# A change to a kernel

A Trainium2 kernel in raw Bass. Each change is traced through the code before it is run; then its result is given, and at the end why.

## The inputs

From the reference program:

~~~python
kernel_name = 'mk_hybrid_d1_jaxref_r4_de6e15'
~~~

The reference program's inputs, by name, type and shape:

~~~text
L0_attn_a_x: float32 [8, 512, 256]
L0_attn_a_ln1_g: float32 [256]
L0_attn_a_ln1_b: float32 [256]
L0_attn_a_ln2_g: float32 [256]
L0_attn_a_ln2_b: float32 [256]
L0_attn_a_rms_w: float32 [256]
L0_attn_a_in_proj_w: float32 [256, 512]
L0_attn_a_conv_w: float32 [256, 4]
L0_attn_a_conv_b: float32 [256]
L0_attn_a_x_proj_w: float32 [256, 96]
L0_attn_a_dt_proj_w: float32 [64, 256]
L0_attn_a_dt_proj_b: float32 [256]
L0_attn_a_A_log: float32 [256, 16]
L0_attn_a_D_param: float32 [256]
L0_attn_a_out_proj_w: float32 [256, 256]
L0_attn_a_ffn_w1: float32 [256, 1024]
L0_attn_a_ffn_b1: float32 [1024]
L0_attn_a_ffn_w2: float32 [1024, 256]
L0_attn_a_ffn_b2: float32 [256]
L0_attn_b_w_att_val: float32 [16, 16, 16]
L0_attn_b_wv_w: float32 [256, 256]
L0_attn_b_wv_b: float32 [256]
L0_attn_b_out_w: float32 [256, 256]
L0_attn_b_out_b: float32 [256]
L0_ffn_wf: float32 [256, 256]
L0_ffn_uf: float32 [256, 256]
L0_ffn_bf: float32 [256]
L0_ffn_wi: float32 [256, 256]
L0_ffn_ui: float32 [256, 256]
L0_ffn_bi: float32 [256]
L0_ffn_wc: float32 [256, 256]
L0_ffn_uc: float32 [256, 256]
L0_ffn_bc: float32 [256]
L0_ffn_wo: float32 [256, 256]
L0_ffn_uo: float32 [256, 256]
L0_ffn_bo: float32 [256]
L0_ffn_in_c: float32 [256]
~~~

## The kernel

This version passes the check below. Parts that the changes do not touch are left out, as marked.

~~~python
import numpy as np
import concourse.bass as bass
from concourse import mybir
from contextlib import ExitStack
F32 = mybir.dt.float32
BF16 = mybir.dt.bfloat16
ALU = mybir.AluOpType
ACT = mybir.ActivationFunctionType
AXIS = mybir.AxisListType
P = 128
D = 256
NB, L = 8, 512
NT = L // P
NF = D // P
NS = 16
SG = 4
EB = P // SG
NJ = D // EB
TAPS = 4
# ... lines 20 to 25 left out
EPS = 1e-5
# ... lines 27 to 38 left out
NU = 2 * NB
NSC = HU * NT
class Count:
    def __init__(self, sem):
        self.sem, self.n = sem, 0
    def up(self, ins, by=1):
        ins.then_inc(self.sem, by)
        self.n += by
def first_uses():
# ... lines 48 to 52 left out
    for i in range(-2, NB + 2):
        mid, front, back, gate = (0 <= i + d < NB for d in (1, 2, -1, -2))
        if mid:
            use("act", "xi", i + 1, 2)
        if back:
# ... lines 58 to 62 left out
        if mid:
            use("act", "z", i + 1, 2)
        if back:
            use("act", "bturn", i - 1, 2)
        if mid:
            use("act", "xp", i + 1, 1)
        if back:
            use("act", "ffn", i - 1, 4)
        if mid:
            use("act", "dt", i + 1, 2)
        if back:
# ... lines 74 to 76 left out
        if back:
            use("dve", "ffn_out", i - 1, 2)
        if gate:
            use("dve", "gf", i - 2, 2)
        if front:
            use("act", "fturn", i + 2, 2)
    return place, who
def second_uses():
# ... lines 85 to 88 left out
    for p in range(-4, NU):
        b, odd = p // 2, p % 2
        end, front, gate = 0 <= p - 1 < NU, odd and b + 2 < NB, 0 <= b - 1 < NB
# ... lines 92 to 96 left out
        if front:
# ... lines 98 to 101 left out
        if front:
            use(("q", b + 2, 0), "act")
            use(("q", b + 2, 1), "act")
        if odd and gate:
            for name in ("gc", "gf"):
# ... lines 107 to 127 left out
    use(("gf", last, 1), "act")
# ... lines 129 to 131 left out
def build(nc, t_in, out):
    ctx = ExitStack()
    with ctx:
        sem = lambda name: ctx.enter_context(nc.semaphore(name))
# ... lines 136 to 158 left out
        feat = lambda v: v.rearrange("p (f t) -> p f t", f=NF)
# ... lines 160 to 163 left out
        half_bias, in_c2, conv_half, A_neg = sb("half_bias", 4), sb("in_c2", NF), sb("conv_half", 10), sb("A_neg", NJ * SG)
        c_state = sb("c_state", NF, L)
# ... lines 166 to 169 left out
        f_stats, f_mv, f_neg, f_rs, f_nb = sb("f_stats", NT, 6), sb("f_mv", NT, 2), sb("f_neg", NT), sb("f_rs", 2, NT), sb("f_nb", 2, NT)
        f_sq = sb("f_sq", NT)
        bg_stats, bg_mv, bg_neg, bg_rs, bg_nb = ([sb(f"{n}{i}", *shape) for i in range(2)] for n, shape in (
            ("bg_stats", (NT, 6)), ("bg_mv", (NT, 2)), ("bg_neg", (NT,)), ("bg_rs", (NT,)), ("bg_nb", (NT,))))
        col = lambda name, i=0: vec[:, VEC[name][0] + i:VEC[name][0] + i + 1]
        row = lambda name: rows[:, ROWS.index(name), :]
        over_tiles = lambda r: r.unsqueeze(1).to_broadcast([P, NT, D])
# ... lines 177 to 181 left out
        K0, K1 = (sb1(f"back{i}", NT * D) for i in range(2))
# ... lines 183 to 188 left out
        x_front, xi_pad = sb1("x_front", NT, D), sb1("xi_pad", NF, TAPS - 1 + L)
        sz = [sb1(f"sz{i}", NF, L) for i in range(2)]
        dbc, dd_out = sb1("dbc", L), sb1("dd_out", NF, 2, L)
# ... lines 192 to 197 left out
        T0, T1 = (sb1(f"front{i}", NT * D) for i in range(2))
        mid0, mid1 = (sb1(f"middle{i}", NT * D) for i in range(2))
# ... lines 200 to 231 left out
        w_small, w_mamba, w_ffn, w_gate, w_att = (sem(f"w_{n}") for n in ("small", "mamba", "ffn", "gate", "att"))
        dve_own, act_own, pool_own = sem("dve_own"), sem("act_own"), sem("pool_own")
        set_bias, set_A, exp_A, set_pool, c_init = (sem(n) for n in ("set_bias", "set_A", "exp_A", "set_pool", "c_init"))
        x_in, xh_sent = [sem(f"x_in{i}") for i in range(2)], [sem(f"xh_sent{i}") for i in range(4)]
        x_back_in, xh_back_in = sem("x_back_in"), sem("xh_back_in")
        bc_sent, bc_in = [sem(f"bc_sent{i}") for i in range(2)], [sem(f"bc_in{i}") for i in range(2)]
        dd_sent, dd_in = sem("dd_sent"), [sem(f"dd_in{i}") for i in range(NSLOT)]
# ... lines 239 to 246 stand in the diff
        b_var, b_rstd, h2_ok, xs_ok, n_var, n_rstd, xr_ok, gth_ok, c_new = (sem(n) for n in (
            "b_var", "b_rstd", "h2_ok", "xs_ok", "n_var", "n_rstd", "xr_ok", "gth_ok", "c_new"))
        set_gate, cuo_pe, cuo_ok = sem("set_gate"), sem("cuo_pe"), sem("cuo_ok")
        c2_init, x2_in, xwo_in = sem("c2_init"), [sem(f"x2_in{i}") for i in range(2)], [sem(f"xwo_in{i}") for i in range(2)]
        xc2_ok, th2_ok, x2_ok, a_var, a_rstd, xa_ok, x2b_ok = (sem(n) for n in ("xc2_ok", "th2_ok", "x2_ok", "a_var", "a_rstd", "xa_ok", "x2b_ok"))
        m2_pe, m2_act, m2_dve, cast_ok, sub_ok, v_ok = (sem(n) for n in ("m2_pe", "m2_act", "m2_dve", "cast_ok", "sub_ok", "v_ok"))
# ... lines 253 to 261 left out
        ring = lambda *name: bank(5 + PLACE1[name] % 3)
        def ring_done(e, *name):
            e.wait_ge(r_pe, PLACE1[name] + 1)
# ... lines 265 to 284 left out
        def sp_first(e):
            x_tile = lambda b: t_in["x"][b].rearrange("(t p) d -> p t d", p=P)
            e.dma_start(vec, t_in["vec"]).then_inc(w_small, 16)
            e.dma_start(x_front, x_tile(0)).then_inc(x_in[0], 16)
# ... lines 289 to 302 left out
            def bc_load(b, q):
# ... lines 304 to 306 left out
                src = bc_dram[b % 2].rearrange("(c s q g) t -> s q c (g t)", c=2, s=SG, q=2)
                for c in range(2):
                    e.dma_start(bcb[q][:, c].rearrange("p g t -> p (g t)"),
                                src[:, q, c].unsqueeze(0).to_broadcast([EB, SG, 2 * L])).then_inc(bc_in[q], 16)
            def dd_load(b, j):
# ... lines 312 to 318 left out
                e.dma_start(ddb[n % NSLOT], dd_dram[b % 2][j * EB:(j + 1) * EB].unsqueeze(1)
                            .to_broadcast([EB, SG, 2, L])).then_inc(dd_in[n % NSLOT], 16)
            for i in range(-2, NB + 2):
                s, mid, front, back, gate = (0 <= i + d < NB for d in (0, 1, 2, -1, -2))
# ... lines 323 to 326 left out
                if back:
# ... lines 328 to 338 left out
                if mid:
# ... lines 340 to 351 left out
                if mid:
                    b = i + 1
                    e.wait_ge(du_ok, b + 1)
# ... lines 355 to 358 left out
                    e.dma_start(dd_dram[b % 2].rearrange("(f p) c t -> p f c t", p=P), dd_out).then_inc(dd_sent, 16)
                if front:
# ... lines 361 to 364 left out
                    e.dma_start(rows_of(xh_dram[b % 4]), x_front).then_inc(xh_sent[b % 4], 16)
                    if b + 1 < NB:
                        e.wait_ge(xh_sent[b % 4], 16 * (b // 4 + 1))
                        e.dma_start(x_front, x_tile(b + 1)).then_inc(x_in[(b + 1) % 2], 16)
                    if b == 0:
                        more_weights()
                if mid:
# ... lines 372 to 374 left out
                if back:
                    ring_out(e, "ffn_out", i - 1, 1)
                    e.dma_start(rows_of(x1_dram[i - 1]), x_back).then_inc(x1_sent[(i - 1) % 2], 16)
        def dve_first(e, own):
            e.wait_ge(w_small, 64)
            c0 = VEC["bf"][0]
            e.tensor_scalar(half_bias, vec[:, c0:c0 + 4], 0.5, None, ALU.mult).then_inc(set_bias, 1)
            c1 = VEC["conv_w"][0]
            own.up(e.tensor_scalar(conv_half, vec[:, c1:c1 + 10], 0.5, None, ALU.mult))
            c2 = VEC["in_c"][0]
            e.tensor_scalar(in_c2, vec[:, c2:c2 + NF], 2.0, None, ALU.mult).then_inc(set_bias, 1)
            e.wait_ge(exp_A, 1)
            e.tensor_scalar(A_neg, A_neg, -1.0, None, ALU.mult).then_inc(set_A, 1)
            def moments(src, st, m):
                for t in range(NT):
                    ins = e.bn_stats(st[:, t, :], src[:, t, :])
                own.up(ins)
# ... lines 392 to 426 stand in the diff
                e.wait_ge(conv_ok, 2 * b + 2)
                if b >= 2:
                    ring_done(e, "out", b - 2, 1)
                    e.wait_ge(du_ok, b - 1)
                e.scalar_tensor_tensor(xc[b % 2], dd_out[:, :, 0, :], 1.0, feat(mid0), ALU.add, ALU.mult).then_inc(xc_ok, 1)
            def mid_sz(b):
                e.wait_ge(tanh_ok, 2 * b + 2)
                e.scalar_tensor_tensor(sz[b % 2], dd_out[:, :, 1, :], 1.0, sz[b % 2], ALU.add, ALU.mult).then_inc(sz_ok, 1)
# ... lines 435 to 444 stand in the diff
                h, a = hb[n % NHB], dA[n % 2]
                to = h if u in POOL_HC else a
                e.wait_ge(bx_ok, n + 1)
                for g in range(2):
                    e.wait_ge(dA_ok, 2 * n + g + 1)
                    e.tensor_tensor_scan(to[:, g, :], a[:, g, :], h[:, g, :], 0.0, ALU.mult, ALU.add).then_inc(scan_ok, 1)
                if u not in POOL_HC:
                    e.wait_ge(scan_ok, 2 * n + 2)
                    e.tensor_tensor(h, a, bcb[q][:, 1, :, :], ALU.mult).then_inc(hc_dve, 1)
            def gated(b, f):
                x = xc[b % 2][:, f, :]
                e.wait_ge(sum_pe, 4 * b + 2 * f + 2)
                e.wait_ge(du_ok, b + 1)
                own.up(e.scalar_tensor_tensor(bank(4), x, col("D", f), bank(4), ALU.mult, ALU.add))
                e.wait_ge(own.sem, own.n)
                e.wait_ge(sz_ok, b + 1)
                e.tensor_tensor(x, bank(4), sz[b % 2][:, f, :], ALU.mult).then_inc(yT_ok, 1)
            def back_sum(b):
                e.wait_ge(xh_back_in, 16 * (b + 1))
                for u in range(2):
                    tiles = slice(2 * u, 2 * u + 2)
                    ring_done(e, "out", b, u)
                    e.tensor_tensor(xh_back[:, tiles, :], halves(ring("out", b, u)), xh_back[:, tiles, :], ALU.add).then_inc(r_dve, 1)
            def back_moments(b):
                ring_out(e, "out", b, 1)
                if b > 0:
                    e.wait_ge(h2_ok, b)
                norm_moments(xh_back, 0, b_var)
            def back_new(b):
                e.wait_ge(xs_ok, b + 1)
                for u in range(2):
                    tiles = slice(2 * u, 2 * u + 2)
                    ring_done(e, "ffn_out", b, u)
                    e.tensor_tensor(x_back[:, tiles, :], halves(ring("ffn_out", b, u)), x_back[:, tiles, :], ALU.add).then_inc(r_dve, 1)
# ... lines 479 to 482 left out
            def gate_in(b):
                ring_out(e, "gi", b, 1)
                for f in range(NF):
                    e.wait_ge(gth_ok, 4 * b + f + 1)
                    e.scalar_tensor_tensor(feat(X1)[:, f, :], feat(X1)[:, f, :], 1.0, ring("gc", b, f), ALU.add, ALU.mult).then_inc(r_dve, 1)
            def gate_state(b):
                if b == 0:
# ... lines 490 to 497 stand in the diff
            for i in range(-2, NB + 2):
                s, mid, front, back, gate = (0 <= i + d < NB for d in (0, 1, 2, -1, -2))
                for u in range(NUNIT):
                    if s:
# ... lines 502 to 513 stand in the diff
                        mid_sz(i + 1)
                    if u == 6 and front:
                        front_moments(i + 2)
                    if u == 10 and mid:
                        mid_soft(i + 1)
                    if u == 11 and s:
# ... lines 520 to 527 stand in the diff
                        gate_state(i - 2)
                if i == -1:
                    e.wait_ge(w_gate, 64)
                    e.tensor_scalar(uh, uh, 0.5, None, ALU.mult).then_inc(set_gate, 1)
                    e.tensor_scalar(uo, uo, 0.5, None, ALU.mult).then_inc(set_gate, 1)
        def act_first(e, own):
            e.wait_ge(w_small, 64)
            c2 = VEC["A_log"][0]
            e.activation(A_neg, vec[:, c2:c2 + NJ * SG], ACT.Exp).then_inc(exp_A, 1)
            e.wait_ge(set_A, 1)
            e.wait_ge(set_bias, 2)
            e.wait_ge(set_pool, 2)
            def front_apply(b):
                e.wait_ge(f_rstd, 2 * b + 1)
                if b > 0:
                    ring_done(e, "fturn", b - 1, 1)
# ... lines 544 to 549 stand in the diff
            def front_square(b):
                e.wait_ge(h_ok, b + 1)
                for t in range(NT):
                    ins = e.activation(tok(T1)[:, t, :], tok(T0)[:, t, :], ACT.Square, accum_out=f_sq[:, t:t + 1])
                ins.then_inc(sq_ok, 1)
            def front_rms(b):
                e.wait_ge(f_rstd, 2 * b + 2)
                e.wait_ge(xh_ok, b + 1)
                for t in range(NT):
                    ins = e.activation(tok(T0)[:, t, :], tok(T0)[:, t, :], ACT.Copy, scale=f_sq[:, t:t + 1])
                ins.then_inc(m_ok, 1)
            def front_turned(b):
                for f in range(NF):
                    ring_done(e, "fturn", b, f)
                    e.activation(feat(T1)[:, f, :], ring("fturn", b, f), ACT.Copy, scale=col("rms_w", f)).then_inc(r_act, 1)
            def mid_xi(b):
                for f in range(NF):
# ... lines 567 to 572 stand in the diff
                    ring_done(e, "z", b, f)
                    if b >= 2:
                        e.wait_ge(yT_ok, 2 * (b - 2) + 2)
                    e.activation(sz[b % 2][:, f, :], ring("z", b, f), ACT.Copy, scale=0.5).then_inc(r_act, 1)
            def mid_th(b):
                e.wait_ge(conv_ok, 2 * b + 2)
                if b > 0:
                    e.wait_ge(dd_sent, 16 * b)
                e.activation(dd_out[:, :, 0, :], feat(mid0), ACT.Tanh).then_inc(tanh_ok, 1)
            def mid_tz(b):
                ring_out(e, "z", b, 1)
                e.activation(dd_out[:, :, 1, :], sz[b % 2], ACT.Tanh).then_inc(tanh_ok, 1)
            def mid_dbc(b):
                ring_done(e, "xp", b, 0)
                if b > 0:
                    e.wait_ge(bc_sent[(b - 1) % 2], 16 * ((b - 1) // 2 + 1))
                e.activation(dbc[0:NR, :], ring("xp", b, 0)[0:NR, :], ACT.Copy).then_inc(r_act, 1)
            def mid_dt(b):
                for f in range(NF):
                    ring_done(e, "dt", b, f)
                    e.activation(feat(mid0)[:, f, :], ring("dt", b, f), ACT.Abs, bias=col("dt_b", f))
                    e.activation(feat(mid1)[:, f, :], ring("dt", b, f), ACT.Relu, bias=col("dt_b", f)).then_inc(r_act, 1)
            def mid_soft(b):
                ring_out(e, "dt", b, 1)
                own.up(e.activation(mid0, mid0, ACT.Exp, scale=-1.0))
                e.wait_ge(own.sem, own.n)
                e.wait_ge(sz_ok, b + 1)
                own.up(e.activation(dd_out[:, :, 1, :], feat(mid0), ACT.Identity, bias=1.0))
                e.wait_ge(own.sem, own.n)
                e.wait_ge(xc_ok, b + 1)
                e.activation(dd_out[:, :, 0, :], dd_out[:, :, 1, :], ACT.Ln).then_inc(soft_ok, 1)
            def decay(b, u):
# ... lines 605 to 612 left out
                for g in range(2):
                    a = (4 * f + jj) * SG + 2 * q + g
                    e.activation(dA[n % 2][:, g, :], ddb[k % NSLOT][:, 0, :], ACT.Exp, scale=A_neg[:, a:a + 1]).then_inc(dA_ok, 1)
            def apply(src, dst, which, done):
                for t in range(NT):
                    ins = e.activation(dst[:, t, :], src[:, t, :], ACT.Identity, scale=bg_rs[which][:, t:t + 1], bias=bg_nb[which][:, t:t + 1])
                ins.then_inc(done, 1)
            def back_apply(b):
                e.wait_ge(b_rstd, b + 1)
                if b > 0:
                    ring_done(e, "ffn_out", b - 1, 1)
                apply(xh_back, tok(K0), 0, h2_ok)
            def back_turned(b):
                for f in range(NF):
                    ring_done(e, "bturn", b, f)
                    e.activation(feat(K1)[:, f, :], ring("bturn", b, f), ACT.Identity, scale=col("ln2_g", f),
                                 bias=col("ln2_b", f)).then_inc(r_act, 1)
            def back_relu(b, c):
                name, k = ffn(c)
                ring_done(e, name, b, k)
                if c == 6 and b > 0:
                    e.wait_ge(xwo1_sent[(b - 1) % 2], 16 * ((b - 1) // 2 + 1))
                e.activation(relu[c], ring(name, b, k), ACT.Relu, bias=col("ffn_b1", c)).then_inc(r_act, 1)
# ... lines 636 to 638 left out
            def gate_turned(b):
                for f in range(NF):
                    ring_done(e, "gturn", b, f)
                    e.activation(feat(X0)[:, f, :], ring("gturn", b, f), ACT.Copy).then_inc(r_act, 1)
            def gate_xwo(b):
                for u in range(2):
                    ring_done(e, "xwo", b, u)
                    e.activation(tok(G2)[:, 2 * u:2 * u + 2, :], halves(ring("xwo", b, u)), ACT.Copy).then_inc(r_act, 1)
            def gate_i(b):
                for f in range(NF):
                    ring_done(e, "gi", b, f)
                    e.activation(feat(X1)[:, f, :], ring("gi", b, f), ACT.Tanh, bias=half_bias[:, 2 + f:3 + f], scale=0.5).then_inc(r_act, 1)
            def gate_c(b):
                for f in range(NF):
                    ring_done(e, "gc", b, f)
                    e.activation(ring("gc", b, f), ring("gc", b, f), ACT.Tanh, bias=col("bc", f), scale=1.0).then_inc(gth_ok, 1)
            def gate_f(b):
                for f in range(NF):
                    ring_done(e, "gf", b, f)
                    e.activation(ring("gf", b, f), ring("gf", b, f), ACT.Tanh, bias=half_bias[:, f:f + 1], scale=0.5).then_inc(gth_ok, 1)
            for i in range(-2, NB + 2):
                s, mid, front, back, gate = (0 <= i + d < NB for d in (0, 1, 2, -1, -2))
                if s:
                    decay(i, 0)
                for u in range(NUNIT):
                    if s and u + 1 < NUNIT:
                        decay(i, u + 1)
                    if u == 0 and gate:
                        gate_apply(i - 2)
                    if u == 0 and mid:
# ... lines 669 to 682 stand in the diff
                    if u == 6 and back:
                        back_turned(i - 1)
                    if u == 6 and mid:
                        mid_dbc(i + 1)
                    if u == 7 and back:
                        for c in range(4):
                            back_relu(i - 1, c)
                    if u == 8 and mid:
                        mid_dt(i + 1)
                    if u == 8 and back:
                        back_relu(i - 1, 4)
# ... lines 694 to 704 stand in the diff
                        front_square(i + 2)
                    if u == 13 and front:
                        front_rms(i + 2)
                    if u == 15 and gate:
                        gate_f(i - 2)
                    if u == 15 and front:
                        front_turned(i + 2)
        def pool_first(e, own):
            e.memset(neg_half, -0.5).then_inc(set_pool, 1)
            e.memset(xi_pad[:, :, 0:TAPS - 1], 0.0).then_inc(set_pool, 1)
            e.memset(c_state, 0.0).then_inc(c_init, 1)
            e.wait_ge(w_small, 64)
            e.wait_ge(set_bias, 2)
            e.wait_ge(set_pool, 1)
            for f in range(NF):
# ... lines 720 to 734 stand in the diff
            def front_scale(b):
                e.wait_ge(h_raw, b + 1)
# ... lines 737 to 746 stand in the diff
            def bx(b, u):
                f, q, jj = UNITS[u]
                n, k = NUNIT * b + u, NJ * b + 4 * f + jj
                e.wait_ge(dd_in[k % NSLOT], 16 * (k // NSLOT + 1))
                e.wait_ge(bc_in[q], 32 * (b + 1))
                if n >= NHB:
                    e.wait_ge(sum_pe, (n - NHB) // 4 + 1)
                e.tensor_tensor(hb[n % NHB], ddb[k % NSLOT][:, 1:2, :].to_broadcast([P, 2, L]), bcb[q][:, 0, :, :],
                                ALU.mult).then_inc(bx_ok, 1)
            def hC(b, u):
# ... lines 757 to 759 left out
                e.tensor_tensor(hb[n % NHB], hb[n % NHB], bcb[q][:, 1, :, :], ALU.mult).then_inc(hc_pool, 1)
            def back_residual(b):
                e.wait_ge(x_back_in, 16 * (b + 1))
                own.up(e.tensor_tensor(x_back, x_back, over_tiles(row("ffn_b2")), ALU.add))
                e.wait_ge(own.sem, own.n)
                ring_out(e, "out", b, 1)
                e.tensor_tensor(x_back, x_back, xh_back, ALU.add).then_inc(xs_ok, 1)
            AHEAD = 3
            for i in range(-2, NB + 2):
                s, mid, front, back, gate = (0 <= i + d < NB for d in (0, 1, 2, -1, -2))
                if s:
# ... lines 771 to 780 stand in the diff
                        back_residual(i - 1)
                    if u == 6 and mid:
                        e.wait_ge(sz_ok, i + 2)
                    if u == 6 and front:
                        front_power(i + 2)
                    if s and u in POOL_HC:
                        hC(i, u)
                    if u == 10 and mid:
                        mid_du(i + 1)
                    if u == 9 and front:
# ... lines 791 to 796 stand in the diff
                        bx(i, u + AHEAD)
        def pe_first(e):
            e.wait_ge(w_small, 64)
            def turn(src, f, to):
                for t in range(NT):
                    ins = e.transpose(to[:, t * P:(t + 1) * P], src[:, t, f * P:(f + 1) * P], ident)
# ... lines 803 to 811 left out
            def turned(name, b, src):
                for f in range(NF):
                    ring_free(e, name, b, f)
                    turn(tok(src), f, ring(name, b, f)).then_inc(r_pe, 1)
            def front(b):
                e.wait_ge(m_ok, b + 1)
                turned("fturn", b, T0)
            def mid_in(b, name, part):
# ... lines 820 to 822 left out
                for f in range(NF):
                    ring_free(e, name, b, f)
                    w = slice(part * D + f * P, part * D + (f + 1) * P)
                    product(ring(name, b, f), [(w_in[:, k, w], feat(T1)[:, k, :]) for k in range(NF)]).then_inc(r_pe, 1)
            def mid_xp(b):
                e.wait_ge(xc_ok, b + 1)
                ring_free(e, "xp", b, 0)
                product(ring("xp", b, 0)[0:NR, :], [(w_xp[:, k, :], xc[b % 2][:, k, :]) for k in range(NF)]).then_inc(r_pe, 1)
            def mid_dt(b):
                ring_out(e, "xp", b, 0)
                for f in range(NF):
                    ring_free(e, "dt", b, f)
                    product(ring("dt", b, f), [(w_dt[0:RANK, f * P:(f + 1) * P], dbc[0:RANK, :])]).then_inc(r_pe, 1)
# ... lines 836 to 846 left out
            def back_out(b):
                e.wait_ge(yT_ok, 2 * b + 2)
                for u in range(2):
                    ring_free(e, "out", b, u)
                    token_product(ring("out", b, u), u, xc[b % 2], w_out).then_inc(r_pe, 1)
# ... lines 852 to 854 left out
            def back_first(b, c):
# ... lines 856 to 861 left out
                product(ring(name, b, k), [(w1[:, j, c * P:(c + 1) * P], feat(K1)[:, j, :]) for j in range(NF)]).then_inc(r_pe, 1)
            def back_second(b, u):
                ring_out(e, "ffn4", b, 3)
                ring_free(e, "ffn_out", b, u)
                for t in (2 * u, 2 * u + 1):
                    ins = product(halves(ring("ffn_out", b, u))[:, t % 2, :],
# ... lines 868 to 872 left out
            def gate_xwo(b):
                if b == 0:
                    e.wait_ge(w_gate, 64)
                ring_out(e, "gturn", b, 1)
                for u in range(2):
                    ring_free(e, "xwo", b, u)
                    token_product(ring("xwo", b, u), u, feat(X0), wo).then_inc(r_pe, 1)
            def gate_one(b, name, g):
# ... lines 881 to 885 left out
                for f in range(NF):
                    ring_free(e, name, b, f)
                    w = slice(g * D + f * P, g * D + (f + 1) * P)
                    product(ring(name, b, f), [(wx[:, j, w], feat(X0)[:, j, :]) for j in range(NF)]
                            + [(uh[:, j, w], c_state[:, j, :]) for j in range(NF)]).then_inc(r_pe, 1)
            for i in range(-2, NB + 2):
                s, mid, front_, back, gate = (0 <= i + d < NB for d in (0, 1, 2, -1, -2))
                if back:
                    sums(i - 1, 3)
                if mid:
                    mid_in(i + 1, "xi", 0)
                if back:
                    back_out(i - 1)
                if gate:
                    gate_turn(i - 2)
                    gate_xwo(i - 2)
                    gate_one(i - 2, "gi", 1)
                if mid:
                    mid_in(i + 1, "z", 1)
                if back:
                    back_turn(i - 1)
                if mid:
# ... lines 908 to 910 left out
                if back:
                    for c in range(4):
                        back_first(i - 1, c)
                if mid:
                    mid_dt(i + 1)
                if back:
# ... lines 917 to 922 left out
                if back:
# ... lines 924 to 926 left out
                if back:
                    back_second(i - 1, 1)
                if gate:
                    gate_one(i - 2, "gf", 0)
                if front_:
                    front(i + 2)
# ... lines 933 to 953 left out
        def sp_second(e):
# ... lines 955 to 1032 left out
            for b in range(NB):
                e.wait_ge(out_ok, b + 1)
                src = out_x[b] if b < NB - 1 else x2[b % 3]
                e.dma_start(out[b].rearrange("(t p) d -> p t d", p=P), src).then_inc(out_sent[b % 2], 16)
            for i in range(2):
                e.wait_ge(out_sent[i], 16 * NB // 2)
        def dve_second(e, own):
            e.wait_ge(yT_ok, 2 * NB)
            e.wait_ge(w_att, 64)
            for u in range(2):
                e.wait_ge(cuo_pe, u + 1)
                e.tensor_tensor(cuo[:, 2 * u:2 * u + 2, :], halves(bank(5 + u)), att_rows[:, 2, :].unsqueeze(1).to_broadcast([P, 2, D]),
                                ALU.add).then_inc(cuo_ok, 1)
# ... lines 1046 to 1048 left out
            def spread(src, which, half):
                for t in (2 * half, 2 * half + 1):
                    ins = e.bn_stats(stats[which][:, t, :], src[:, t, :])
                own.up(ins)
            def spread_end(which, var):
                e.wait_ge(own.sem, own.n)
                for t in range(NT):
                    ins = e.bn_aggr(mv[which][:, t, :], stats[which][:, t, :])
                own.up(ins)
                e.wait_ge(own.sem, own.n)
                e.tensor_scalar(rstd[which].unsqueeze(2), mv[which][:, :, 1:2], EPS, None, ALU.add).then_inc(var, 1)
            def apply(src, dst, which, half):
                for t in (2 * half, 2 * half + 1):
                    ins = e.tensor_scalar(dst[:, t, :], src[:, t, :], mv[which][:, t, 0:1], rstd[which][:, t:t + 1],
                                          ALU.subtract, ALU.mult)
                return ins
            used = Count(max_dve)
            def top(p, s):
# ... lines 1067 to 1070 left out
                used.up(e.tensor_reduce(mx[u % 2][:, n:n + 1], bank(used.n % 2), AXIS.X, ALU.max))
            def minus(u):
# ... lines 1073 to 1075 left out
                used.up(e.tensor_scalar(nm[0:NSC, :], bank(used.n % 2)[0:NSC, 0:P], -1.0, None, ALU.mult))
                e.wait_ge(used.sem, used.n)
                own.up(e.tensor_copy(nm_parts[0:NSC, 0, :], nm[0:NSC, :]))
            def minus_part(u, c):
                e.wait_ge(own.sem, own.n)
                own.up(e.tensor_tensor(nm[0:NSC, :], nm[0:NSC, :], nm_parts[0:NSC, c - 1, :], ALU.subtract))
# ... lines 1082 to 1085 left out
                else:
                    own.up(ins)
# ... lines 1088 to 1092 left out
            def divide(u, k):
                misc_done(e, ("ends", u, k))
                p5 = misc(("ends", u, k)).rearrange("p (t h e) -> p t h e", t=2, e=VW)
                own.up(e.reciprocal(rden[:, 2 * k:2 * k + 2, :].unsqueeze(3), p5[:, :, :, HD:HD + 1]))
# ... lines 1097 to 1099 left out
                for t in (2 * k, 2 * k + 1):
                    ins = e.tensor_tensor(on[:, t, :].rearrange("p (h e) -> p h e", e=HD), p5[:, t % 2, :, 0:HD],
                                          rden[:, t, :].unsqueeze(2).to_broadcast([P, HU, HD]), ALU.mult)
                ins.then_inc(m2_dve, 1)
            def x3_add(b, k):
# ... lines 1105 to 1108 left out
                ins = e.tensor_tensor(x2[b % 3][:, tiles, :], halves(misc(("o", b, k))), x2[b % 3][:, tiles, :], ALU.add)
# ... lines 1110 to 1118 left out
            def first_x2():
                e.wait_ge(cuo_ok, 2)
                e.wait_ge(xwo_in[0], 16)
                e.tensor_tensor(xw[0], xw[0], cuo, ALU.add).then_inc(xc2_ok, 1)
                e.wait_ge(th2_ok, 1)
                e.wait_ge(x2_in[0], 16)
                e.tensor_tensor(x2[0], xs[0], xw[0], ALU.add).then_inc(x2_ok, 1)
            def first_sub(c):
                if c == 1:
                    e.wait_ge(cast_ok, 3)
                    e.wait_ge(sub_ok, 2)
                    e.tensor_tensor(feat(H0), feat(A2), parts[0][:, 0, :, :], ALU.subtract).then_inc(sub_ok, 1)
                else:
                    e.wait_ge(cast_ok, 4)
                    e.tensor_tensor(parts[0][:, 2, :, :], feat(H0), parts[0][:, 1, :, :], ALU.subtract).then_inc(sub_ok, 1)
# ... lines 1134 to 1141 left out
            def first_cast(n, c):
                if c:
                    src = feat(A0 if n else H0)
                    e.wait_ge(sub_ok, 1 if n else 3)
                elif n == 1:
                    src = feat(A1)
                    misc_out(e, ("turn", 0, 1))
                else:
                    src = feat(A2)
                    misc_out(e, ("q", 0, 1))
                e.tensor_copy(parts[n][:, c, :, :], src).then_inc(cast_ok, 1)
            def v_add(b, t):
# ... lines 1154 to 1160 left out
                ins = e.tensor_tensor(v_sb[b % 2][:, t, :, 0:HD], ps[:, t % 2, :].rearrange("p (h e) -> p h e", e=HD),
                                      att_rows[:, 0, :].rearrange("p (h e) -> p h e", e=HD), ALU.add)
                if t % 2 == 1:
                    ins.then_inc(m2_dve, 1)
            def gate_p(b, f):
                misc_out(e, ("gi", b, f))
                misc_out(e, ("gc", b, f))
                e.scalar_tensor_tensor(feat(H0)[:, f, :], feat(H0)[:, f, :], 1.0, feat(H3)[:, f, :], ALU.add, ALU.mult).then_inc(p2_ok, 1)
            def gate_keep(b, f):
                misc_out(e, ("gf", b, f))
# ... lines 1171 to 1174 left out
                own.up(e.scalar_tensor_tensor(feat(H3)[:, f, :], feat(H3)[:, f, :], 1.0, c_state[:, f, :], ALU.add, ALU.mult))
            def gate_state(b, f):
                misc_done(e, ("gf", b, 1))
                e.wait_ge(own.sem, own.n)
                e.wait_ge(p2_ok, 2 * b + f + 1)
                e.scalar_tensor_tensor(c_state[:, f, :], feat(H3)[:, f, :], 0.5, feat(H0)[:, f, :], ALU.mult, ALU.add).then_inc(c2_new, 1)
            for p in range(-4, NU):
                b, odd = p // 2, p % 2
                end, front, gate, out_, val = 0 <= p - 1 < NU, b + 2 < NB, 0 <= b - 1 < NB, 0 <= b - 1 < NB, 0 <= b + 1 < NB
                for s in range(NSC):
                    if scores_at(p, s):
                        top(p, s)
                    if s in (0, 1) and odd and front:
# ... lines 1188 to 1219 left out
                    if s in (25, 26) and not odd and front:
# ... lines 1221 to 1223 left out
                    if s == 27 and not odd and front:
# ... lines 1225 to 1247 left out
            for f in range(NF):
                e.wait_ge(last_act, 3 + f)
                e.scalar_tensor_tensor(feat(H0)[:, f, :], feat(H0)[:, f, :], 1.0, feat(H3)[:, f, :], ALU.add, ALU.mult).then_inc(p2_ok, 1)
            for f in range(NF):
                if f == 0:
                    e.wait_ge(last_act, 5)
                else:
                    misc_out(e, ("gf", last, 1))
                own.up(e.scalar_tensor_tensor(feat(H3)[:, f, :], feat(H3)[:, f, :], 1.0, c_state[:, f, :], ALU.add, ALU.mult))
                gate_state(last, f)
            for u in range(2):
                e.wait_ge(cuo_pe, 3 + u)
                e.tensor_tensor(cuo[:, 2 * u:2 * u + 2, :], halves(bank(u)), att_rows[:, 2, :].unsqueeze(1).to_broadcast([P, 2, D]),
                                ALU.add).then_inc(cuo_ok, 1)
            def out_sum(b):
                if b == 0:
                    e.wait_ge(cuo_ok, 4)
                if b < last:
                    e.wait_ge(out_in[b], 32)
                    e.tensor_tensor(out_xwo[b], out_xwo[b], cuo, ALU.add).then_inc(out_dve, 1)
                else:
                    e.wait_ge(xwo2_sent[(b - 1) % 2], 16 * ((b - 1) // 2 + 1))
                    for k in range(2):
                        misc_done(e, ("xwo", b, k))
                        tiles = slice(2 * k, 2 * k + 2)
                        ins = e.tensor_tensor(tok(H2)[:, tiles, :], halves(misc(("xwo", b, k))), cuo[:, tiles, :], ALU.add)
                    ins.then_inc(out_dve, 1)
            def out_add(b):
                e.wait_ge(out_tanh, b + 1)
                x, y = (out_x[b], out_xwo[b]) if b < last else (x2[b % 3], tok(H2))
                e.tensor_tensor(x, x, y, ALU.add).then_inc(out_ok, 1)
# ... lines 1279 to 1284 left out
        def act_second(e, own):
# ... lines 1286 to 1289 left out
            def weigh(p, s):
# ... lines 1291 to 1294 left out
                e.activation(pw[n % NPW], bank(5 + n % 2), ACT.Exp, scale=HD ** -0.5).then_inc(exp_ok, 1)
# ... lines 1296 to 1309 left out
            def cast(b, n, c, f):
                if c == 0:
                    src = feat(A1 if n else A2)
                    misc_out(e, ("turn" if n else "q", b, f))
                else:
                    src = feat(A0)
# ... lines 1316 to 1319 left out
                ins = e.activation(parts[n][:, c, f, :], src[:, f, :], ACT.Copy)
# ... lines 1321 to 1330 left out
            def gate_xwo(b, k):
                if b > 0:
                    e.wait_ge(xwo2_sent[(b - 1) % 2], 16 * ((b - 1) // 2 + 1))
                misc_done(e, ("xwo", b, k))
                e.activation(tok(H2)[:, 2 * k:2 * k + 2, :], halves(misc(("xwo", b, k))), ACT.Copy).then_inc(m2_act, 1)
            def gate_act(b, f, name, dst, scale, bias):
                misc_done(e, (name, b, f))
                if name == "gf":
# ... lines 1339 to 1341 left out
                e.activation(feat(dst)[:, f, :], misc((name, b, f)), ACT.Tanh, bias=bias(f), scale=scale).then_inc(m2_act, 1)
            bias_i, bias_c, bias_f = lambda f: half_bias[:, 2 + f:3 + f], lambda f: col("bc", f), lambda f: half_bias[:, f:f + 1]
            for p in range(-4, NU):
                b, odd = p // 2, p % 2
                end, front, gate = 0 <= p - 1 < NU, b + 2 < NB, 0 <= b - 1 < NB
                split = odd and front and b + 2 > 0
                for s in range(NSC):
# ... lines 1349 to 1354 left out
                    if s in (8, 9) and odd and front:
# ... lines 1356 to 1360 left out
                    if s in (13, 14) and odd and front:
# ... lines 1362 to 1368 left out
                    if s == 19 and not odd and front:
# ... lines 1370 to 1376 left out
                    if s in (27, 29) and not odd and gate:
                        gate_xwo(b - 1, (s - 27) // 2)
                    if s in (26, 30) and odd and gate:
                        gate_act(b - 1, (s - 26) // 4, "gf", H3, 0.5, bias_f)
# ... lines 1381 to 1384 left out
            for n, (dst, scale, bias) in enumerate([(H0, 0.5, bias_i), (H3, 1.0, bias_c), (H3, 0.5, bias_f)]):
                for f in range(NF):
                    if n == 2:
                        e.wait_ge(p2_ok, 2 * last + f + 1)
                    if 2 * n + f < 5:
                        e.wait_ge(last_pe, 2 * n + f + 1)
                        e.activation(feat(dst)[:, f, :], bank(LAST_BANKS[2 * n + f]), ACT.Tanh, bias=bias(f), scale=scale).then_inc(last_act, 1)
                    else:
                        misc_done(e, ("gf", last, 1))
                        e.activation(feat(dst)[:, f, :], misc(("gf", last, 1)), ACT.Tanh, bias=bias(f), scale=scale).then_inc(m2_act, 1)
# ... lines 1395 to 1398 left out
        def pool_second(e, own):
# ... lines 1400 to 1413 left out
            def restart():
                e.memset(c_state, 0.0).then_inc(c2_init, 1)
                for f in range(NF):
                    e.wait_ge(c2_init, 1)
                    e.tensor_scalar(c_state[:, f, :], c_state[:, f, :], in_c2[:, f:f + 1], None, ALU.add).then_inc(c2_init, 1)
            def power(which, var, n, done):
                e.wait_ge(var, n)
                e.tensor_tensor(rstd[which], rstd[which], neg_half[:, 0:NT], ALU.pow).then_inc(done, 1)
            def front_xw(b):
# ... lines 1423 to 1425 left out
                e.tensor_tensor(xw[b % 2], xw[b % 2], cuo, ALU.add).then_inc(xc2_ok, 1)
            def front_x2(b):
# ... lines 1428 to 1432 left out
                e.tensor_tensor(x2[b % 3], xs[b % 2], xw[b % 2], ALU.add).then_inc(x2_ok, 1)
            def front_bias(b):
                e.wait_ge(xa_ok, 2 * b + 2)
                e.tensor_tensor(x2[b % 3], x2[b % 3], over_tiles(att_rows[:, 1, :]), ALU.add).then_inc(x2b_ok, 1)
            def sub(b, n, c):
                if c == 1:
# ... lines 1439 to 1443 left out
                    e.tensor_tensor(feat(A0), feat(A1 if n else A2), parts[n][:, 0, :, :], ALU.subtract).then_inc(sub_ok, 1)
                else:
                    e.wait_ge(cast_ok, 4 * b + (2 if n else 4))
                    e.tensor_tensor(parts[n][:, 2, :, :], feat(A0), parts[n][:, 1, :, :], ALU.subtract).then_inc(sub_ok, 1)
            for p in range(-4, NU):
                b, odd = p // 2, p % 2
                front, gate = b + 2 < NB, not odd and 0 <= b - 1 < NB
                if not odd and front and b + 2 > 0:
# ... lines 1452 to 1454 left out
                if not odd and front:
# ... lines 1456 to 1458 left out
                if odd and front:
# ... lines 1460 to 1471 left out
        def pe_second(e):
            def turn(src, f, to):
                for t in range(NT):
                    ins = e.transpose(to[:, t * P:(t + 1) * P], src[:, t, f * P:(f + 1) * P], ident)
# ... lines 1476 to 1492 left out
            def score(p, s):
# ... lines 1494 to 1499 left out
                used.up(e.matmul(bank(used.n % 2), qp[u % 3][0:NROW, h, t * P:(t + 1) * P], kp[u % 3][0:NROW, h, :], start=True, stop=True))
            def max_turn(u):
                e.wait_ge(max_dve, used.n - 1 if u + 1 < NU else used.n)
                used.up(e.transpose(bank(used.n % 2)[0:NSC, 0:P], mx[u % 2], ident))
# ... lines 1504 to 1562 left out
            def gate_xwo(b, t):
                if t == 0:
                    misc_out(e, ("gturn", b, 1))
                token_tile("xwo", b, t, feat(H1), wo)
# ... lines 1567 to 1578 left out
            for p in range(-4, NU):
                b, odd = p // 2, p % 2
                end, front, gate = 0 <= p - 1 < NU, odd and b + 2 < NB, 0 <= b - 1 < NB
                for s in range(NSC):
# ... lines 1583 to 1598 left out
                    if s in (7, 8) and front:
# ... lines 1600 to 1602 left out
                    if s in (11, 12) and front:
# ... lines 1604 to 1720 left out
~~~

## The check

Each version is built for the chip and then run in the instruction-level simulator with its race detector on. The run must end, and the outputs must be finite and agree with the reference within bounds. A version can fail by a data race, a semaphore race, a deadlock, NaN or inf, wrong values, a read of memory that it has not written, or a refusal by the build. The simulator fills memory that was never written with NaN and refuses most reads of bytes that still belong to an earlier tile.

## Change 1, to the kernel above

~~~diff
--- before.py
+++ after.py
@@ -239,8 +239,8 @@
         x1_sent, xwo1_sent = [sem(f"x1_sent{i}") for i in range(2)], [sem(f"xwo1_sent{i}") for i in range(2)]
         f_var, f_rstd, h_raw, h_ok, xn_ok, xh_ok, sq_ok, m_ok = (sem(n) for n in (
             "f_var", "f_rstd", "h_raw", "h_ok", "xn_ok", "xh_ok", "sq_ok", "m_ok"))
-        conv_ok, tanh_ok, xc_ok, sz_ok, soft_ok, d_ok, du_ok = (sem(n) for n in (
-            "conv_ok", "tanh_ok", "xc_ok", "sz_ok", "soft_ok", "d_ok", "du_ok"))
+        tap_ok, conv_ok, tanh_ok, xc_ok, sz_ok, soft_ok, part_ok, d_ok, du_ok = (sem(n) for n in (
+            "tap_ok", "conv_ok", "tanh_ok", "xc_ok", "sz_ok", "soft_ok", "part_ok", "d_ok", "du_ok"))
         bx_ok, dA_ok, scan_ok, hc_dve, hc_pool = (sem(n) for n in ("bx_ok", "dA_ok", "scan_ok", "hc_dve", "hc_pool"))
         sum_pe, yT_ok = sem("sum_pe"), sem("yT_ok")
         r_pe, r_act, r_dve = sem("r_pe"), sem("r_act"), sem("r_dve")
@@ -392,35 +392,24 @@
                 e.wait_ge(own.sem, own.n)
                 for t in range(NT):
                     ins = e.bn_aggr(m[:, t, :], st[:, t, :])
-                own.up(ins)
-                e.wait_ge(own.sem, own.n)
+                return ins
             def front_moments(b):
                 e.wait_ge(x_in[b % 2], 16 * (b // 2 + 1))
-                moments(x_front, f_stats, f_mv)
                 if b > 0:
                     e.wait_ge(xn_ok, b)
-                e.tensor_scalar(f_neg.unsqueeze(2), f_mv[:, :, 0:1], -1.0, None, ALU.mult)
-                e.tensor_scalar(f_rs[:, 0, :].unsqueeze(2), f_mv[:, :, 1:2], EPS, None, ALU.add)
-                e.tensor_scalar(f_rs[:, 1, :].unsqueeze(2), f_mv[:, :, 1:2], 1.0 + EPS, EPS * EPS, ALU.mult, ALU.add).then_inc(f_var, 1)
-            def front_square(b):
-                e.wait_ge(sq_ok, b + 1)
-                e.tensor_scalar(f_sq, f_sq, 1.0 / D, EPS, ALU.mult, ALU.add).then_inc(f_var, 1)
+                moments(x_front, f_stats, f_mv).then_inc(f_var, 1)
             def norm_moments(src, which, var):
-                moments(src, bg_stats[which], bg_mv[which])
-                e.tensor_scalar(bg_neg[which].unsqueeze(2), bg_mv[which][:, :, 0:1], -1.0, None, ALU.mult)
-                e.tensor_scalar(bg_rs[which].unsqueeze(2), bg_mv[which][:, :, 1:2], EPS, None, ALU.add).then_inc(var, 1)
+                moments(src, bg_stats[which], bg_mv[which]).then_inc(var, 1)
             def conv(b, f):
                 w = lambda k: conv_half[:, f * TAPS + k:f * TAPS + k + 1]
                 cv = feat(mid0)[:, f, :]
                 ring_out(e, "xi", b, f)
-                if b > 0 and f == 0:
-                    e.wait_ge(d_ok, b)
-                own.up(e.tensor_scalar(cv, xi_pad[:, f, TAPS - 1:], w(TAPS - 1), conv_half[:, 8 + f:9 + f], ALU.mult, ALU.add))
+                e.wait_ge(tap_ok, 2 * b + f + 1)
                 for k in range(TAPS - 1):
-                    e.wait_ge(own.sem, own.n)
                     ins = e.scalar_tensor_tensor(cv, xi_pad[:, f, k:k + L], w(k), cv, ALU.mult, ALU.add)
                     if k < TAPS - 2:
                         own.up(ins)
+                        e.wait_ge(own.sem, own.n)
                 ins.then_inc(conv_ok, 1)
             def mid_xc(b):
                 e.wait_ge(tanh_ok, 2 * b + 1)
@@ -435,10 +424,8 @@
             def mid_soft(b):
                 ln, w_ = dd_out[:, :, 0, :], dd_out[:, :, 1, :]
                 e.wait_ge(soft_ok, b + 1)
-                own.up(e.scalar_tensor_tensor(w_, w_, 1.0, feat(mid0), ALU.subtract, ALU.subtract))
-                own.up(e.tensor_tensor(ln, ln, feat(mid1), ALU.add))
-                e.wait_ge(own.sem, own.n)
-                e.tensor_tensor(ln, ln, w_, ALU.subtract).then_inc(d_ok, 1)
+                e.scalar_tensor_tensor(w_, w_, 1.0, feat(mid0), ALU.subtract, ALU.subtract).then_inc(part_ok, 1)
+                e.tensor_tensor(ln, ln, feat(mid1), ALU.add).then_inc(part_ok, 1)
             def scan(b, u):
                 f, q, jj = UNITS[u]
                 n = NUNIT * b + u
@@ -490,8 +477,9 @@
                     e.wait_ge(c_init, 1 + NF)
                 else:
                     e.wait_ge(c_new, b)
+                ring_done(e, "gf", b, 1)
                 for f in range(NF):
-                    e.wait_ge(gth_ok, 4 * b + 4)
+                    e.wait_ge(gth_ok, 4 * b + 3 + f)
                     e.scalar_tensor_tensor(c_state[:, f, :], ring("gf", b, f), 1.0, c_state[:, f, :], ALU.add, ALU.mult).then_inc(r_dve, 1)
                 ring_out(e, "gf", b, 1)
                 e.scalar_tensor_tensor(c_state, c_state, 0.5, feat(X1), ALU.mult, ALU.add).then_inc(c_new, 1)
@@ -502,12 +490,12 @@
                         scan(i, u)
                     if u == 0 and back:
                         gated(i - 1, 1)
+                    if u == 1 and back:
+                        back_sum(i - 1)
                     if u == 2 and back:
-                        back_sum(i - 1)
+                        back_moments(i - 1)
                     if u in (1, 2) and mid:
                         conv(i + 1, u - 1)
-                    if u == 3 and back:
-                        back_moments(i - 1)
                     if u == 4 and mid:
                         mid_xc(i + 1)
                     if u == 6 and mid:
@@ -520,8 +508,6 @@
                         gated(i, 0)
                     if u == 11 and gate:
                         gate_in(i - 2)
-                    if u == 12 and front:
-                        front_square(i + 2)
                     if u == 14 and back:
                         back_new(i - 1)
                     if u == 15 and gate:
@@ -544,6 +530,7 @@
                 for t in range(NT):
                     ins = e.activation(tok(T0)[:, t, :], x_front[:, t, :], ACT.Identity, scale=f_rs[:, 1, t:t + 1], bias=f_nb[:, 1, t:t + 1])
                 ins.then_inc(h_raw, 1)
+            def front_norm(b):
                 for t in range(NT):
                     ins = e.activation(x_front[:, t, :], x_front[:, t, :], ACT.Identity, scale=f_rs[:, 0, t:t + 1], bias=f_nb[:, 0, t:t + 1])
                 ins.then_inc(xn_ok, 1)
@@ -567,6 +554,10 @@
                     ring_done(e, "xi", b, f)
                     if b > 0:
                         e.wait_ge(conv_ok, 2 * (b - 1) + f + 1)
+                    if b > 0 and f == 0:
+                        e.wait_ge(d_ok, b)
+                    e.activation(feat(mid0)[:, f, :], ring("xi", b, f), ACT.Identity, scale=conv_half[:, f * TAPS + TAPS - 1:f * TAPS + TAPS],
+                                 bias=conv_half[:, 8 + f:9 + f]).then_inc(tap_ok, 1)
                     e.activation(xi_pad[:, f, TAPS - 1:], ring("xi", b, f), ACT.Copy).then_inc(r_act, 1)
             def mid_z(b):
                 for f in range(NF):
@@ -669,14 +660,14 @@
                         mid_xi(i + 1)
                     if u == 2 and gate:
                         gate_turned(i - 2)
-                    if u == 2 and mid:
+                    if u == 2 and gate:
+                        gate_xwo(i - 2)
+                    if u == 3 and mid:
                         mid_th(i + 1)
-                    if u == 3 and gate:
-                        gate_xwo(i - 2)
+                    if u == 3 and back:
+                        back_apply(i - 1)
                     if u == 4 and gate:
                         gate_i(i - 2)
-                    if u == 4 and back:
-                        back_apply(i - 1)
                     if u == 5 and mid:
                         mid_z(i + 1)
                         mid_tz(i + 1)
@@ -694,11 +685,13 @@
                         back_relu(i - 1, 5)
                     if u == 8 and front:
                         front_apply(i + 2)
-                    if u == 9 and mid:
-                        mid_soft(i + 1)
                     if u == 9 and back:
                         back_relu(i - 1, 6)
                         back_relu(i - 1, 7)
+                    if u == 9 and mid:
+                        mid_soft(i + 1)
+                    if u == 10 and front:
+                        front_norm(i + 2)
                     if u == 11 and gate:
                         gate_c(i - 2)
                     if u == 11 and front:
@@ -720,15 +713,24 @@
                 e.wait_ge(c_init, 1)
                 e.tensor_scalar(c_state[:, f, :], c_state[:, f, :], in_c2[:, f:f + 1], None, ALU.add).then_inc(c_init, 1)
             def front_power(b):
-                e.wait_ge(f_var, 2 * b + 1)
+                e.wait_ge(f_var, b + 1)
+                own.up(e.tensor_scalar(f_rs[:, 0, :].unsqueeze(2), f_mv[:, :, 1:2], EPS, None, ALU.add))
+                own.up(e.tensor_scalar(f_rs[:, 1, :].unsqueeze(2), f_mv[:, :, 1:2], 1.0 + EPS, EPS * EPS, ALU.mult, ALU.add))
+                own.up(e.tensor_scalar(f_neg.unsqueeze(2), f_mv[:, :, 0:1], -1.0, None, ALU.mult))
+                e.wait_ge(own.sem, own.n)
                 own.up(e.tensor_tensor(f_rs, f_rs, neg_half.rearrange("p (a t) -> p a t", a=2), ALU.pow))
                 e.wait_ge(own.sem, own.n)
                 e.tensor_tensor(f_nb, f_neg.unsqueeze(1).to_broadcast([P, 2, NT]), f_rs, ALU.mult).then_inc(f_rstd, 1)
             def front_rms(b):
-                e.wait_ge(f_var, 2 * b + 2)
+                e.wait_ge(sq_ok, b + 1)
+                own.up(e.tensor_scalar(f_sq, f_sq, 1.0 / D, EPS, ALU.mult, ALU.add))
+                e.wait_ge(own.sem, own.n)
                 e.tensor_tensor(f_sq, f_sq, neg_half[:, 0:NT], ALU.pow).then_inc(f_rstd, 1)
             def norm_power(which, var, n, done):
                 e.wait_ge(var, n)
+                own.up(e.tensor_scalar(bg_rs[which].unsqueeze(2), bg_mv[which][:, :, 1:2], EPS, None, ALU.add))
+                own.up(e.tensor_scalar(bg_neg[which].unsqueeze(2), bg_mv[which][:, :, 0:1], -1.0, None, ALU.mult))
+                e.wait_ge(own.sem, own.n)
                 own.up(e.tensor_tensor(bg_rs[which], bg_rs[which], neg_half[:, 0:NT], ALU.pow))
                 e.wait_ge(own.sem, own.n)
                 e.tensor_tensor(bg_nb[which], bg_neg[which], bg_rs[which], ALU.mult).then_inc(done, 1)
@@ -737,10 +739,13 @@
                 own.up(e.tensor_tensor(tok(T0), tok(T0), over_tiles(row("ln1_g")), ALU.mult))
                 e.wait_ge(own.sem, own.n)
                 e.tensor_tensor(tok(T0), tok(T0), over_tiles(row("ln1_b")), ALU.add).then_inc(h_ok, 1)
+            def front_sum(b):
                 e.wait_ge(h_ok, b + 1)
                 e.wait_ge(xn_ok, b + 1)
                 e.tensor_tensor(x_front, x_front, tok(T0), ALU.add).then_inc(xh_ok, 1)
             def mid_du(b):
+                e.wait_ge(part_ok, 2 * b + 2)
+                e.tensor_tensor(dd_out[:, :, 0, :], dd_out[:, :, 0, :], dd_out[:, :, 1, :], ALU.subtract).then_inc(d_ok, 1)
                 e.wait_ge(d_ok, b + 1)
                 e.wait_ge(xc_ok, b + 1)
                 e.tensor_tensor(dd_out[:, :, 1, :], dd_out[:, :, 0, :], xc[b % 2], ALU.mult).then_inc(du_ok, 1)
@@ -771,10 +776,10 @@
                     for u in range(AHEAD):
                         bx(i, u)
                 for u in range(NUNIT):
+                    if u == 2 and back:
+                        norm_power(0, b_var, i, b_rstd)
                     if u in (1, 2) and mid:
                         e.wait_ge(conv_ok, 2 * (i + 1) + u)
-                    if u == 3 and back:
-                        norm_power(0, b_var, i, b_rstd)
                     if u == 4 and mid:
                         e.wait_ge(xc_ok, i + 2)
                     if u == 4 and back:
@@ -791,6 +796,7 @@
                         front_scale(i + 2)
                     if u == 12 and front:
                         front_rms(i + 2)
+                        front_sum(i + 2)
                     if u == 14 and back:
                         norm_power(1, n_var, i, n_rstd)
                     if s and u + AHEAD < NUNIT:
~~~

### Trace

1. Hunks in order.
 - Semaphores: adds `tap_ok` and `part_ok`.
 - DVE moments: `moments` returns its last `bn_aggr`, which now increments `f_var`/`var`. The scalar steps on `f_neg`, `f_rs`, `bg_neg`, `bg_rs` and DVE's `front_square` leave.
 - DVE `conv`: its first tap leaves, with `wait_ge(d_ok, b)`; it waits `tap_ok`.
 - DVE `mid_soft`: loses the last subtract and gains `part_ok`.
 - DVE `gate_state`: waits `ring_done("gf", b, 1)`, then `gth_ok` at `4*b+3+f`.
 - DVE schedule: `back_sum` to u=1, `back_moments` to u=2.
 - ACT: `front_norm` is split off to u=10; `mid_xi` writes the tap into `mid0`; `mid_th`, `gate_xwo`, `back_apply` and `mid_soft` move.
 - Pool: takes the scalar steps, `f_sq` scaling and the `d_ok` subtract; `front_sum` moves to u=12; `norm_power(0)` to u=2.

2. New tap: does ACT read `conv_half` before it is written? The writer is DVE, `own.up(e.tensor_scalar(conv_half, ...))`, an increment ACT never waits on. DVE issues `half_bias` (`set_bias` 1), `conv_half`, `in_c2` (`set_bias` 2), then `A_neg` (`set_A`). ACT waits `set_A` 1 and `set_bias` 2, both carried at value by later DVE instructions. The Trainium skill gives VectorE a strict FIFO, with the next op not starting until the pipe empties, so an increment from a later op covers this one. Closed.

3. Does the tap overwrite `mid0` still in use? For b=0 nothing earlier uses it in this loop. For b=1, ACT waits `conv_ok` 1 and, at f=0, `d_ok` 1. `d_ok` 1 comes from Pool's subtract after `part_ok` 2, and those two increments are DVE's readers of `mid0` and `mid1`. The f=1 tap follows on ACT's own queue. For b=7: `d_ok` 7, `part_ok` 14. `mid1`, rewritten by ACT's `mid_dt`, is covered by the same wait earlier in ACT's queue.

4. DVE side of conv: k=0 reads `cv` after `tap_ok` 2b+f+1 (b=0: 1, 2; b=7: 15, 16) and `xi_pad` after `ring_out`. k=0 and k=1 each raise `own` and wait for it; k=2 raises `conv_ok`. Every read of `cv` has a wait in front. The ring bank is read twice by ACT, and only the second, the Copy, raises `r_act`, so PE cannot reuse the bank during the tap. An activation may read PSUM with `[P,1]` scale and bias from SBUF: legal.

5. Is the moved statistics work ordered? `front_moments(b)` waits `xn_ok` b before any new `bn_stats`. `xn_ok` b follows `front_norm(b-1)`, itself after `f_rstd`, hence after Pool's reads of `f_mv` and `f_neg` and ACT's reads of `f_rs` and `f_nb`. Pool then waits `f_var` b+1 (1 to 8; one increment each now), writes three small tiles, waits `own`, does the power, waits, multiplies. All operands are SBUF, legal for GpSimd.

6. `f_sq`: ACT's four Squares write it, the last raises `sq_ok`; Pool scales, waits, powers, raising `f_rstd` to 2b+2, ACT's own wait. Counts remain two `f_rstd` per b.

7. Back norm: `back_moments` waits `h2_ok` b before overwriting `bg_mv[0]`; `h2_ok` follows `b_rstd`, after Pool's reads. Pool's writes of `bg_rs[0]` come after `b_var` b+1, so after ACT's previous apply. For index 1 the caller is in left-out lines; the old callee wrote the same `bg_mv[1]` and `bg_rs[1]`, the latter read on other engines, so a wait ahead of the call also covers the new writers.

8. Softplus: `ln` and `w_` are written by DVE in different halves, raising `part_ok` to 2b+1 and 2b+2. Pool waits 2b+2, subtracts into half 0, waits `d_ok` b+1, then multiplies into half 1. The wait orders both the read of `ln` and the overwrite of `w_`. The arithmetic equals the old form. SP's dd store waits `du_ok`, after both. `d_ok` has only Pool as incrementer, `part_ok` only DVE.

9. `gate_state`: could f=0 write `c_state` while PE still reads it for gf half 1? `gate_one` reads both `j` halves for each f, so lowering the wait to 4b+3 alone would expose that. `ring_done(e, "gf", b, 1)` comes before the loop and waits for PE's second product. `gth_ok` for b=0 is 1, 2 from `gate_c` and 3, 4 from `gate_f`; half f waits 3+f. ACT may then work on half 1 in another bank, since consecutive places take `5 + place % 3`. Closed.

10. `front_norm` at ACT u=10 rewrites `x_front` in place after `front_apply` on the same queue. Pool's `front_sum` waits `h_ok` and `xn_ok`, then raises `xh_ok`, which ACT's `front_rms` at u=13 awaits before changing T0. Pool's u=12 `front_rms` needs ACT u=11 only. No cycle.

11. Cycles from moved code. DVE `back_sum` at u=1 needs PE's `out`, which needs `yT_ok` from `gated(i-1, 1)` at u=0 and xi banks freed by ACT at u=0. `back_moments` at u=2 feeds Pool u=2, which stands before Pool's conv wait; ACT `back_apply` is at u=3. ACT's u=2 `gate_xwo` needs PE work right after `back_out`. Pool's u=10 needs DVE u=10, which needs ACT's u=9 `mid_soft` and `bx(10)`, issued at Pool u=7.

12. `back_relu(6)` now precedes ACT `mid_soft` and waits `xwo1_sent` of the item before. Does SP send that only behind `du_ok`? The sending line is left out. The blocks printed after SP's `du_ok` wait are headed mid, front, mid, back with only short gaps, so nothing printed puts that store there.

13. Nothing found breaks. The riskiest new access is the early `c_state` write, closed by `ring_done(e, "gf", b, 1)`; next is the tap into `mid0`, closed by `e.wait_ge(d_ok, b)`. The residual risk is hidden SP order in step 12 and the hidden index-1 caller. The forecast is a pass.

Verdict before the run: it passes the check (chance of passing: 85 in 100).

### Result

The version passed the check. It also gave the right result on a Trainium2 chip.

## Why change 1 passed

A near version failed with a data race:

~~~text
RaceCondition: Single-core race (core 0)
WRITE(c_state) without proper synchronization with prior op READ(c_state) which is PE instruction #335, but this WRITE is only synchronized with PE instructions through #332.
Prior Instruction I-10005 :  PE Matmult out=[dt.float32@psum_set+3072:[[4096, 128], [1, 512]]] in=[dt.float32@c_state_set:[[1024, 128], [1, 512]], dt.float32@uh_set+128:[[1536, 128], [1, 128]]] start_tensor_calc=False stop_tensor_calc=False tile_size=(128, 128) tile_position=(0, 0) 
[cut]
~~~

From that version to this one:

~~~diff
--- before.py
+++ after.py
@@ -478,4 +478,5 @@
                 else:
                     e.wait_ge(c_new, b)
+                ring_done(e, "gf", b, 1)
                 for f in range(NF):
                     e.wait_ge(gth_ok, 4 * b + 3 + f)
~~~

The tightest spot is `gate_state`. Each `gate_one(b, "gf", 0)` product for half f reads both halves of `c_state` (`for j in range(NF)`), while DVE overwrites `c_state[:, f, :]` in place. The change lowers the f=0 wait from `4 * b + 4` to `4 * b + 3 + f`. ACT's `gate_f` raises value 4b+3 after half 0's product alone.

The new `ring_done(e, "gf", b, 1)` stands before the loop and holds both writes until PE's half-1 product has finished. The earlier kernel had this order through 4b+4, because ACT raises that only after `ring_done` for half 1.

The near version lacks exactly that line. Its message names PE #335: `c_state_set` at offset 0 (j=0), `uh_set+128` (f=1, g=0), output `psum_set+3072`, which is 6 × 512, bank 6. That is the third of half 1's four products. The write was ordered only through #332, the last of half 0's four. So the flagged write is likely f=0, the one waiting only 4b+3.

The rule comes from the code and the message: a write needs a wait covering every earlier reader on another engine. The tap into `mid0` holds separately, by `e.wait_ge(d_ok, b)` in ACT's `mid_xi`.

The trace in hindsight. Step 9 decided it: "lowering the wait to 4b+3 alone would expose that" is the near version's race, closed there by the right line.

Step 2 closes by "so an increment from a later op covers this one", which holds; only its clause on the pipe is a bad reason. The Trainium skill calls the DRAIN a start-to-start gap, not a data-visibility fence. There is also a longer chain: `moments` waits `own` at a count that includes `conv_half`, then `f_var`, `f_rstd`, `m_ok` and the "xi" product that ACT awaits.

Steps 7 and 12 rested on left-out lines (the index-1 caller, SP's `xwo1_sent` store). The pass settles both for the simulator, and the right chip result agrees for that run.

To carry over. When a wait on a downstream engine's counter is lowered so that an in-place update can start earlier, list every reader of the buffer, including the other half's matmuls, and find the wait that still covers the last of them.
